# A change to a kernel

A Trainium2 kernel in raw Bass. Each change is traced through the code before it is run; then its result is given, and at the end why.

## The inputs

From the reference program:

~~~python
kernel_name = 'mk_adaln_d1_jaxref_r8_3658cc'
_drawn_inputs = setup_inputs
def setup_inputs(seed: int=0):
    np.random.seed(seed)
    _w = jnp.asarray
    def _L0_attn_setup():
        import jax, jax.numpy as jnp
        import numpy as np
        N_HEAD = 16
        EPS = 1e-06
        def _linear_attention(q, k, v):
            B, H, D = (q.shape[1], q.shape[2], q.shape[3])
            def step(carry, qkv_t):
                S, z = carry
                qt, kt, vt = qkv_t
                S = S + kt[..., :, None] * vt[..., None, :]
                z = z + kt
                num = jnp.einsum('bhi,bhij->bhj', qt, S)
                den = jnp.sum(qt * z, axis=-1, keepdims=True)
                return ((S, z), num / (den + EPS))
            S0 = jnp.zeros((B, H, D, D), q.dtype)
            z0 = jnp.zeros((B, H, D), q.dtype)
            _, y = jax.lax.scan(step, (S0, z0), (q, k, v))
            return y
        key = jax.random.key(seed)
        k1, k2, k3 = jax.random.split(key, 3)
        B, T, C = (2, 256, 128)
        x = jax.random.normal(k1, (B, T, C), dtype=jnp.float32)
        w_attn = jax.random.normal(k2, (C, 3 * C), dtype=jnp.float32) * 0.02
        w_proj = jax.random.normal(k3, (C, C), dtype=jnp.float32) * 0.02
        return {'x': x, 'w_attn': w_attn, 'w_proj': w_proj}
    _L0_attn_in = _L0_attn_setup()
    def _L0_ffn_setup():
        import jax, jax.numpy as jnp
        import numpy as np
        D = 128
        H = 512
        E = 8
        B, N = (2, 256)
        key = jax.random.key(seed)
        ks = jax.random.split(key, 5)
        x = jax.random.normal(ks[0], (B, N, D), dtype=jnp.float32)
        W1 = jax.random.normal(ks[1], (E, D, H), dtype=jnp.float32) / np.sqrt(D)
        W2 = jax.random.normal(ks[2], (E, H, D), dtype=jnp.float32) / np.sqrt(H)
        Wg = jax.random.normal(ks[3], (D, E), dtype=jnp.float32) / np.sqrt(D)
        bg = jax.random.normal(ks[4], (E,), dtype=jnp.float32) * 0.01
        return {'x': x, 'W1': W1, 'W2': W2, 'Wg': Wg, 'bg': bg}
    _L0_ffn_in = _L0_ffn_setup()
    _L0_c = _w((lambda *s: np.random.randn(*s).astype(np.float32) * 0.05)(2, 128))
    _L0_wmod = _w((lambda *s: np.random.randn(*s).astype(np.float32) * 0.05)(128, 6 * 128) * 128 ** (-0.5))
    _d = {'L0_attn_x': _L0_attn_in['x'], 'L0_attn_w_attn': _L0_attn_in['w_attn'], 'L0_attn_w_proj': _L0_attn_in['w_proj'], 'L0_ffn_W1': _L0_ffn_in['W1'], 'L0_ffn_W2': _L0_ffn_in['W2'], 'L0_ffn_Wg': _L0_ffn_in['Wg'], 'L0_ffn_bg': _L0_ffn_in['bg'], 'L0_c': _L0_c, 'L0_wmod': _L0_wmod}
    _x0 = _d['L0_attn_x']
    _d['L0_attn_x'] = jax.random.normal(jax.random.fold_in(jax.random.key(seed), 1), (2, 2048, 128), dtype=_x0.dtype)
    del _x0
    return _d
def setup_inputs(seed=0):
    import zlib
    import numpy as np
    out = dict(_drawn_inputs(seed))
    spreads = {}
    factors = {'L0_attn_w_attn': 8.0, 'L0_attn_w_proj': 8.0, 'L0_ffn_bg': 3.051}
    for name, (base, spread) in spreads.items():
        noise = np.random.default_rng([zlib.crc32(name.encode()), seed]).standard_normal(out[name].shape)
        drawn = base * np.exp(spread * noise) if base else spread * noise
        out[name] = jnp.asarray(drawn.astype(out[name].dtype))
    for name, factor in factors.items():
        out[name] = (out[name] * factor).astype(out[name].dtype)
    return out
~~~

## The kernel

This version passes the check below. Parts that the changes do not touch are left out, as marked.

~~~python
from contextlib import ExitStack
import concourse.bass as bass
from concourse import mybir
F32 = mybir.dt.float32
I32 = mybir.dt.int32
ALU = mybir.AluOpType
ACT = mybir.ActivationFunctionType
AX = mybir.AxisListType
B, T, C = 2, 2048, 128
HEADS, HD = 16, 8
E, HID = 8, 512
P = 128
NT = B * T // P
GT = 4
HEAD, TAIL = slice(0, 2 * GT), slice(2 * GT, NT)
FIRST, LAST = (0, 1), (2, 3)
G = NT // GT
L = 64
HC = HID // P
SLOT_TILES = NT + E - 1
EXPERT_TILES = NT + 1
REGION = EXPERT_TILES * P
CHUNKS = GT * P // L
QUADS = 4
ROW = 3 * C + 8
NO_TOKEN = 8192
RING = 6
WBUFS = 3
ROUNDS = -(-SLOT_TILES // RING)
EARLY = GT * (G - 2) - (E - 1)
OPEN = -(-EARLY // RING)
TURN_AT, LOGITS_AT, RANK_AT, SCATTER_AT = 4, 5, 6, 6
EPS = 1e-5
DEN_EPS = 1e-6
MOD_MIN = 0.25
def wait_ge(eng, sem, value):
    if not isinstance(value, int) or value > 0:
        eng.wait_ge(sem, value)
class Count:
    def __init__(self, eng, sem, before=0):
        self.eng, self.sem, self.before, self.n = eng, sem, before, 0
    def link(self, *instructions):
        for ins in instructions:
            if ins is not None:
                self.n += 1
                ins.then_inc(self.sem, 1)
        self.eng.wait_ge(self.sem, self.before + self.n)
def build(nc, x, w_attn, w_proj, w1, w2, wg, bg, c, wmod, out):
    sorted_rows = nc.dram_tensor("sorted_rows", ((E * EXPERT_TILES + 1) * P, ROW), F32, kind="Internal").ap()
    with ExitStack() as ctx:
        def sb(name, shape, dt=F32):
            return ctx.enter_context(nc.sbuf_tensor(name, shape, dt))
        def sem(name):
            return ctx.enter_context(nc.semaphore(name))
# ... lines 55 to 69 left out
        sa_col = sb("sa_col", [P, B])
        ca1_col = sb("ca1_col", [P, B])
        mod_bc = sb("mod_bc", [P, B, 4, C])
        gate_a = sb("gate_a", [P, B, 2, C])
        gate_s = sb("gate_s", [P, B, 2, C])
        ident = sb("ident", [P, P])
        ones = sb("ones", [P, P])
        zeros = sb("zeros", [P, ROW])
        upper = sb("upper", [P, P])
        block = sb("block", [P, P])
        block_b = sb("block_b", [P, B, 4 * HD])
        quad_head = sb("quad_head", [P, QUADS])
        causal = sb("causal", [P, QUADS, L])
        iota_tok = sb("iota_tok", [1, E, NT])
        iota_tile = sb("iota_tile", [1, ROUNDS * RING, E])
        prefer = sb("prefer", [P, GT, E])
        stats = sb("stats", [P, NT, 6])
        mean = sb("mean", [P, NT])
        var = sb("var", [P, NT])
        diff = sb("diff", [P, NT])
        root = sb("root", [P, NT])
        rstd, shift = sb("rstd", [P, NT]), sb("shift", [P, NT])
        minus_half = sb("minus_half", [P, GT])
        stats2 = sb("stats2", [P, GT, 6])
        mean2, diff2, var2, guess2, newton2, rstd2 = (
# ... lines 95 to 101 left out
        q_t = [sb(f"q_t{n}", [P, GT * P]) for n in range(2)]
        k_t = [sb(f"k_t{n}", [P, GT * P]) for n in range(2)]
        k_q = [sb(f"k_q{n}", [P, QUADS, GT * P]) for n in range(2)]
        q_m = [sb(f"q_m{n}", [P, QUADS, GT * P]) for n in range(2)]
        k_n = [sb(f"k_n{n}", [P, CHUNKS, C]) for n in range(2)]
        v_n = [sb(f"v_n{n}", [P, CHUNKS, L]) for n in range(2)]
# ... lines 108 to 161 left out
        bank = [ctx.enter_context(nc.psum_tensor(f"bank{n}", [P, 512], F32)) for n in range(8)]
# ... lines 163 to 165 left out
        LOGIT, RANK, TOTAL = (F0[:, i * GT * E:(i + 1) * GT * E] for i in range(3))
# ... lines 167 to 169 left out
        consts, masks = sem("consts"), sem("masks")
        c_exp_done, c_ready, cols_mm, mod_mm, quad_ready, mod_out, gate_chain, gates_ready = (
            sem(n) for n in ("c_exp_done", "c_ready", "cols_mm", "mod_mm", "quad_ready", "mod_out", "gate_chain",
                             "gates_ready"))
# ... lines 174 to 177 left out
        eq_ready, ek_ready, q_ready, k_ready, qm_ready = (
            sem(n) for n in ("eq_ready", "ek_ready", "q_ready", "k_ready", "qm_ready"))
        v_ready, kn_ready, kq_ready, qz_ready, inv_ready, inv_mm, rden_ready = (
            sem(n) for n in ("v_ready", "kn_ready", "kq_ready", "qz_ready", "inv_ready", "inv_mm", "rden_ready"))
# ... lines 182 to 184 left out
        var2_ready, guess2_ready, norm2_ready, centred, plain_ready = (
            sem(n) for n in ("var2_ready", "guess2_ready", "norm2_ready", "centred", "plain_ready"))
# ... lines 187 to 199 left out
        def close_runs(eng, queue_experts):
            for e in queue_experts:
                row = eng.value_load(tail_i[0:1, e:e + 1], min_val=e * REGION, max_val=e * REGION + NT * P)
                eng.dma_start(sorted_rows[bass.ds(row, P)], zeros[:]).then_inc(closed, 16)
# ... lines 204 to 208 left out
        def _(sp):
# ... lines 210 to 217 left out
            def tile_of(n):
                return sp.value_load(t_row_i[0:1, n:n + 1] if isinstance(n, int) else t_row_i[0:1, bass.ds(n, 1)],
                                     min_val=0, max_val=E * EXPERT_TILES)
            def fetch(tile, row, there):
                sp.dma_start(row, sorted_v[bass.ds(tile, 1)].rearrange("o p c -> p (o c)")).then_inc(there, 16)
            def load(n, ring):
                tile = tile_of(n)
                if not isinstance(n, int) or n >= RING * OPEN:
                    sp.wait_ge(yrow_ready, n - RING + 1)
                fetch(tile, slot_row[ring], row_in[ring])
# ... lines 228 to 253 left out
        def _(pool):
            chain = Count(pool, pool_chain)
            chain.link(nc.gpsimd.memset(zeros[:], 0.0))
            pool.dma_start(sorted_v[E * EXPERT_TILES], zeros[:]).then_inc(scattered[1], 16)
            chain.link(nc.gpsimd.memset(ident[:], 0.0))
            nc.gpsimd.affine_select(out=ident[:], in_=ident[:], compare_op=ALU.not_equal, fill=1.0, base=0,
# ... lines 260 to 267 left out
            nc.gpsimd.affine_select(out=bl, in_=bl, compare_op=ALU.is_ge, fill=0.0, base=HD - 1,
                                    pattern=[[HD, HEADS], [0, HD]], channel_multiplier=-1).then_inc(masks, 1)
            chain.link(nc.gpsimd.memset(causal[:], 1.0))
            for half in range(2):
                rows = slice(L * half, L * half + L)
                nc.gpsimd.affine_select(out=causal[rows], in_=causal[rows], compare_op=ALU.is_ge, fill=0.0, base=0,
                                        pattern=[[0, QUADS], [1, L]], channel_multiplier=-1).then_inc(masks, 1)
                pool.wait_ge(masks, 2 + half)
            for n in range(2):
                nc.gpsimd.memset(v_m[n][:], 0.0).then_inc(masks, 1)
            for n in range(2):
                nc.gpsimd.memset(k_q[n][:], 0.0).then_inc(masks, 1)
            for n in range(2):
                nc.gpsimd.memset(k_n[n][:], 0.0).then_inc(masks, 1)
            for n in range(2):
                chain.link(nc.gpsimd.memset(row_buf[n][:, :, 3 * C:ROW], 0.0))
# ... lines 284 to 287 left out
            nc.gpsimd.iota(iota_tok[:], pattern=[[0, E], [P, NT]], base=0, channel_multiplier=0,
                           allow_small_or_imprecise_dtypes=True).then_inc(masks, 1)
            nc.gpsimd.iota(iota_tile[:], pattern=[[1, ROUNDS * RING], [0, E]], base=0, channel_multiplier=0,
                           allow_small_or_imprecise_dtypes=True).then_inc(masks, 1)
            nc.gpsimd.iota(prefer[:], pattern=[[0, GT], [-1, E]], base=E, channel_multiplier=0,
                           allow_small_or_imprecise_dtypes=True).then_inc(masks, 1)
            nc.gpsimd.iota(counts[:], pattern=[[REGION, E], [0, GT + 1]], base=0, channel_multiplier=0,
                           allow_small_or_imprecise_dtypes=True).then_inc(masks, 1)
            nc.gpsimd.iota(region[:], pattern=[[REGION, E]], base=0, channel_multiplier=0,
                           allow_small_or_imprecise_dtypes=True).then_inc(masks, 1)
            for j in range(RING):
                chain.link(nc.gpsimd.memset(eights[:, j:j + 1], float(E ** j)))
            chain.link(nc.gpsimd.memset(done_e[:], 0.0))
            chain.link(nc.gpsimd.memset(minus_half[:], -0.5))
            chain.link(nc.gpsimd.memset(carry[:], 1.0))
            nc.gpsimd.memset(carry[:, :, 0:1], 0.0).then_inc(masks, 1)
            gates = Count(pool, gate_chain)
            pool.wait_ge(var_ready, 2)
            nc.gpsimd.tensor_tensor(root[:, TAIL], var[:, TAIL], minus_half[:, 0:1].broadcast_to([P, NT - 2 * GT]), ALU.pow
                                    ).then_inc(root_ready, 1)
            pool.wait_ge(probs_ready, 2)
            for b in range(B):
                g_in = mod_bc[:, b, 0:4:3, :]
# ... lines 311 to 314 left out
                gates.link(nc.gpsimd.tensor_tensor(g_in, gate_a[:, b], gate_s[:, b], ALU.mult))
            pool.wait_ge(wproj_in, 16)
            for b in range(B):
                last = nc.gpsimd.tensor_tensor(wproj_b[:, b], wproj[:], mod_bc[:, b, 0], ALU.mult)
# ... lines 319 to 321 left out
            for n in range(2):
                nc.gpsimd.tensor_copy(row_buf[n][:, :, 2 * C:3 * C].rearrange("p (b s) c -> p b s c", b=B),
                                      mod_bc[:, :, 3, :].unsqueeze(2).broadcast_to([P, B, 2, C])
                                      ).then_inc(gate_rows, 1)
            def route_root(r):
                pool.wait_ge(var2_ready, r + 1)
                nc.gpsimd.tensor_tensor(guess2[:], var2[:], minus_half[:], ALU.pow).then_inc(guess2_ready, 1)
            def route_norm(r, par):
                ready = r + 1 if isinstance(r, int) else pool.to_reg(r + 1)
                x1, h2 = row_buf[par][:, :, C:2 * C], row_buf[par][:, :, 0:C]
                pool.wait_ge(masks, 2)
                pool.wait_ge(norm2_ready, ready)
                nc.gpsimd.tensor_tensor(h2, x1, mean2[:].unsqueeze(2).broadcast_to([P, GT, C]), ALU.subtract
                                        ).then_inc(centred, 1)
                pool.wait_ge(masks, 2)
                pool.wait_ge(centred, ready)
                nc.gpsimd.tensor_tensor(h2, h2, rstd2[:].unsqueeze(2).broadcast_to([P, GT, C]), ALU.mult
                                        ).then_inc(plain_ready, 1)
            def route_scatter(r, par):
                there = r + 1 if isinstance(r, int) else pool.to_reg(r + 1)
                pool.wait_ge(gate_rows, 2)
                pool.wait_ge(slots_ready, there)
                for t in range(GT):
                    pool.indirect_dma_start(sorted_rows,
                                            bass.IndirectOffsetOnAxis(ap=slot_i[par][:, t:t + 1], axis=0),
                                            row_buf[par][:, t, :], None).then_inc(scattered[par], 16)
            def route(r, par):
                route_root(r)
                route_norm(r, par)
                route_scatter(r, par)
            with pool.Fori(0, G // 2 - 1) as k:
                route(2 * k, 0)
                route(2 * k + 1, 1)
            route_root(G - 2)
            route_norm(G - 2, 0)
            route_root(G - 1)
            route_scatter(G - 2, 0)
            def rows_out(n, ring):
                ready = n + 1 if isinstance(n, int) else pool.to_reg(n + 1)
                pool.wait_ge(gate_rows, 2)
                pool.wait_ge(yrow_ready, ready)
                pool.indirect_dma_start(out_rows, bass.IndirectOffsetOnAxis(ap=slot_token[ring][:], axis=0),
                                        y_row[ring], None, bounds_check=B * T - 1, oob_is_err=False
                                        ).then_inc(row_out[ring], 16)
            for n in range(RING * OPEN):
                if n == SCATTER_AT:
                    route_scatter(G - 1, 1)
                rows_out(n, n % RING)
            with pool.Fori(OPEN, ROUNDS - 1) as k:
                for ring in range(RING):
                    rows_out(RING * k + ring, ring)
# ... lines 373 to 375 left out
        def _(act):
# ... lines 377 to 382 left out
            nc.scalar.activation(c_exp[:], c_col[:], ACT.Exp, scale=-1.0).then_inc(c_exp_done, 1)
            def front_norm(f):
                if not isinstance(f, int) or f:
                    if isinstance(f, int) and f == 2:
                        act.wait_ge(norm_ready, 2)
                    act.wait_ge(xt_mm, f)
                for t in range(GT):
                    n = GT * f + t
                    last = nc.scalar.activation(xhat[:, t:t + 1, :], x_all[:, bass.ds(n, 1), :], ACT.Identity,
                                                bias=shift[:, bass.ds(n, 1)], scale=rstd[:, bass.ds(n, 1)])
                last.then_inc(xhat_ready, 1)
            def front_ht(f):
                act.wait_ge(xt_mm, f + 1)
                for b in range(B):
                    cols = slice(2 * P * b, 2 * P * b + 2 * P)
                    last = nc.scalar.activation(h_t[:, cols], F0[:, cols], ACT.Identity, bias=sa_col[:, b:b + 1],
                                                scale=ca1_col[:, b:b + 1])
                last.then_inc(ht_ready, 1)
            def front_exp(f, chain):
                act.wait_ge(q_mm, f + 1)
                chain.link(nc.scalar.activation(relu_q[:], F1[:], ACT.Relu, scale=-1.0))
                act.wait_ge(q_ready, f)
                nc.scalar.activation(exp_q[:], relu_q[:], ACT.Exp, scale=-1.0).then_inc(eq_ready, 1)
                act.wait_ge(k_mm, f + 1)
                chain.link(nc.scalar.activation(relu_k[:], F2[:], ACT.Relu, scale=-1.0))
                act.wait_ge(k_ready, f)
                nc.scalar.activation(exp_k[:], relu_k[:], ACT.Exp, scale=-1.0).then_inc(ek_ready, 1)
            def masked_q(f, par):
                act.wait_ge(q_ready, f + 1)
                for a in range(QUADS):
                    last = nc.scalar.activation(q_m[par][:, a, :], q_t[par][:], ACT.Copy, scale=quad_head[:, a:a + 1])
                last.then_inc(qm_ready, 1)
            def front_v(f, par):
                act.wait_ge(v_mm, f + 1)
                nc.scalar.activation(v_n[par][:], F0[:].rearrange("p (n c) -> p n c", n=CHUNKS), ACT.Copy)
                for half in range(2):
                    rows = slice(L * half, L * half + L)
                    for a in range(2):
                        at = HD * (2 * half + a)
                        last = nc.scalar.activation(
                            v_m[par][rows, :, a, :].rearrange("p n (q r) -> p n q r", q=QUADS)[:, :, :, at:at + HD],
                            F0[rows].rearrange("p (n q a j) -> p n q a j", n=CHUNKS, q=QUADS, a=2)[:, :, :, a, :],
                            ACT.Copy)
                last.then_inc(v_ready, 1)
                act.wait_ge(k_ready, f + 1)
                for q in range(QUADS):
                    rows = slice(32 * q, 32 * q + 32)
                    last = nc.scalar.activation(k_q[par][rows, q, :], k_t[par][rows, :], ACT.Copy)
                last.then_inc(kq_ready, 1)
            def front_kn(f, par):
                act.wait_ge(kt_mm, f + 1)
                for half in range(2):
                    rows = slice(L * half, L * half + L)
                    last = nc.scalar.activation(
                        k_n[par][rows].rearrange("p n (q h r) -> p n q h r", q=QUADS, h=2)[:, :, :, half, :],
                        F1[rows].rearrange("p (n q r) -> p n q r", n=CHUNKS, q=QUADS), ACT.Copy)
                last.then_inc(kn_ready, 1)
            def front_rden(f, par):
                act.wait_ge(inv_mm, f + 1)
                nc.scalar.activation(rden[par][:], F2[:], ACT.Copy).then_inc(rden_ready, 1)
            def route_turned(r):
                act.wait_ge(h2t_mm, r + 1)
                nc.scalar.activation(h2_t[:], F0[:], ACT.Copy).then_inc(h2t_ready, 1)
            def step(g, par, chain, front=True, norm=True, route=True):
                f, fpar = g + 1, 1 - par
                if front:
                    front_ht(f)
                    front_exp(f, chain)
                    front_v(f, fpar)
                    front_kn(f, fpar)
                if norm:
                    front_norm(f + 1)
                if route:
                    route_turned(g - 1)
                if front:
                    masked_q(f, fpar)
                    front_rden(f, fpar)
            act.wait_ge(var_ready, 1)
            nc.scalar.activation(root[:, HEAD], var[:, HEAD], ACT.Sqrt).then_inc(root_ready, 1)
            act.wait_ge(norm_ready, 1)
            front_norm(0)
            front_ht(0)
            act.wait_ge(quad_ready, 1)
            front_exp(0, chain)
            act.wait_ge(masks, 9)
            masked_q(0, 0)
            front_v(0, 0)
            front_norm(1)
            front_kn(0, 0)
            front_rden(0, 0)
            step(0, 0, chain, route=False)
            before = chain.n
            with act.Fori(0, G // 2 - 2) as k:
                step(2 * k + 1, 1, Count(act, act_chain, before + 4 * k))
                step(2 * k + 2, 0, Count(act, act_chain, before + 4 * k + 2))
            chain.n = before + 2 * (G - 4)
            step(G - 3, 1, chain)
            step(G - 2, 0, chain, norm=False)
            step(G - 1, 1, None, front=False, norm=False)
            nc.scalar.activation(gelu_warm[:], c_col[:, 0:1], ACT.Gelu_apprx_tanh)
            def pick_w1(n, wbuf, code, j):
                wait_ge(act, up_mm, n - WBUFS + 1)
                nc.scalar.activation(w1_cur[wbuf], w1_all[:, bass.ds((code >> (3 * j)) & (E - 1), 1)].rearrange(
                    "p o h -> p (o h)"), ACT.Copy).then_inc(w1c_ready, 1)
            def column(n, par):
                wait_ge(act, up_mm, n - 1)
                act.wait_ge(row_mm, n + 1)
                nc.scalar.activation(h_col[par], turn_bank[par][:, 0:P], ACT.Copy).then_inc(col_ready, 1)
            def hidden(n, par):
                wait_ge(act, down_mm, n - 1)
                act.wait_ge(up_mm, n + 1)
                nc.scalar.activation(gelu[par], up_bank[par][:].rearrange("p (k c) -> p k c", k=HC),
                                     ACT.Gelu_apprx_tanh).then_inc(gelu_ready, 1)
            def load_code(codes, k):
                return act.value_load(codes[0:1, k:k + 1] if isinstance(k, int) else codes[0:1, bass.ds(k, 1)],
                                      min_val=0, max_val=E ** RING - 1)
            act.wait_ge(w1_in, 16)
# ... lines 500 to 536 left out
        def _(dve):
            V = nc.vector
            chain = Count(dve, dve_chain)
            def spread(st, mean, diff, var, chain):
                V.tensor_tensor(diff, st[:, :, 1], st[:, :, 4], ALU.subtract)
                V.tensor_tensor(mean, st[:, :, 1], st[:, :, 4], ALU.add)
                chain.link(V.tensor_tensor(var, st[:, :, 2], st[:, :, 5], ALU.add))
                V.tensor_scalar(mean, mean, 0.5, None, ALU.mult)
                V.tensor_scalar(var, var, 1.0 / C, EPS, ALU.mult, ALU.add)
                chain.link(V.tensor_tensor(diff, diff, diff, ALU.mult))
                return V.scalar_tensor_tensor(out=var, in0=diff, scalar=0.25, in1=var, op0=ALU.mult, op1=ALU.add)
            def newton(rstd, guess, tmp, var, chain):
                chain.link(V.tensor_tensor(tmp, guess, guess, ALU.mult))
                chain.link(V.tensor_tensor(tmp, tmp, var, ALU.mult))
                chain.link(V.tensor_scalar(tmp, tmp, -0.5, 1.5, ALU.mult, ALU.add))
                return V.tensor_tensor(rstd, guess, tmp, ALU.mult)
            def first_spread(groups, tiles):
                for g in groups:
                    dve.wait_ge(x_in[g], 32)
                    for t in range(GT):
                        last = V.bn_stats(stats[:, GT * g + t, :], x_all[:, GT * g + t, :])
                chain.link(last)
                spread(stats[:, tiles, :], mean[:, tiles], diff[:, tiles], var[:, tiles], chain
                       ).then_inc(var_ready, 1)
            def first_rstd(tiles):
                chain.link(newton(rstd[:, tiles], root[:, tiles], diff[:, tiles], var[:, tiles], chain))
                V.scalar_tensor_tensor(out=shift[:, tiles], in0=mean[:, tiles], scalar=-1.0, in1=rstd[:, tiles],
                                       op0=ALU.mult, op1=ALU.mult).then_inc(norm_ready, 1)
# ... lines 565 to 575 left out
            V.tensor_scalar(ca1_col[:], F1[:, B:2 * B], 1.0, None, ALU.add)
            V.tensor_copy(bg_bc[:], F2[:, 0:E])
            dve.wait_ge(root_ready, 1)
            chain.link(V.reciprocal(root[:, HEAD], root[:, HEAD]))
            first_rstd(HEAD)
            dve.wait_ge(masks, 1)
            chain.link(V.tensor_reduce(quad_head[:], block[:].rearrange("p (q a j) -> p a q j", q=QUADS, a=QUADS
                                                                       )[:, :, :, 0], AX.X, ALU.add))
            for b in range(B):
                last = V.tensor_copy(block_b[:, b].rearrange("p (a j) -> p a j", j=HD),
                                     quad_head[:].unsqueeze(2).broadcast_to([P, QUADS, HD]))
            last.then_inc(quad_ready, 1)
            V.memset(den[:, 0:1], 0.0).then_inc(y_ready, 2)
            V.memset(den[:, 1:2], 0.0).then_inc(x1_ready, 1)
            first_spread(range(2, G), TAIL)
            dve.wait_ge(mod_mm, 1)
            for b in range(B):
                last = V.tensor_copy(mod_bc[:, b].rearrange("p k c -> p (k c)"), [S0, S1][b][:])
                last.then_inc(probs_ready, 1)
            dve.wait_ge(masks, 3)
            def front_elu_q(f, par):
                dve.wait_ge(eq_ready, f + 1)
                V.scalar_tensor_tensor(out=q_t[par][:], in0=F1[:], scalar=0.0, in1=exp_q[:], op0=ALU.max,
                                       op1=ALU.add).then_inc(q_ready, 1)
            def front_elu_k(f, par):
                dve.wait_ge(ek_ready, f + 1)
                V.scalar_tensor_tensor(out=k_t[par][:], in0=F2[:], scalar=0.0, in1=exp_k[:], op0=ALU.max,
                                       op1=ALU.add).then_inc(k_ready, 1)
            def first_z_and_rden(chain):
                dve.wait_ge(k_ready, 1)
                for b in range(B):
                    cols = slice(2 * P * b, 2 * P * b + 2 * P)
                    last = V.tensor_tensor_scan(z_t[0][:, cols], ones[:, 0:1].broadcast_to([P, 2 * P]),
                                                k_t[0][:, cols], 0.0, ALU.mult, ALU.add)
                chain.link(last)
                V.tensor_tensor(qz[:], z_t[0][:], q_t[0][:], ALU.mult).then_inc(qz_ready, 1)
                rden_and_slots(0, 0, 0, chain, True, False)
            def core_probs(g, s, b, quads=range(QUADS)):
                wait_ge(dve, y_mm, 4 * g + 2 * s - 1)
                for q in quads:
                    dve.wait_ge(score_mm, 16 * g + 8 * s + 4 * b + q + 1)
                    V.tensor_tensor(probs[:, s, b, q, :], score_bank[q % 2][:, 0:QUADS * L],
                                    causal[:].rearrange("p a t -> p (a t)"), ALU.mult).then_inc(probs_ready, 1)
            def core_state(g, u):
                dve.wait_ge(kv_mm, 4 * g + u + 1)
                V.tensor_tensor(state[:, u % 2].rearrange("p b (h r) -> p b h r", h=2),
                                ST[:, 0:B * 2 * HD].rearrange("p (b r) -> p b r", r=2 * HD).unsqueeze(2).broadcast_to(
                                    [P, B, 2, 2 * HD]),
                                block_b[:].rearrange("p b (h r) -> p b h r", h=2), ALU.mult
                                ).then_inc(state_ready, 1)
            def core_y(g, par, u):
                s, half = u // 2, u % 2
                if u == 0:
                    dve.wait_ge(rden_ready, g + 1)
                dve.wait_ge(y_mm, 4 * g + u + 2)
                r = rden[par][:].rearrange("p (b s h t) -> p b s h t", b=B, s=2, h=2)[:, :, s, half, :]
                V.tensor_tensor(y_n[:, s, :, L * half:L * half + L],
                                y_bank[half][:, 0:2 * L].rearrange("p (b t) -> p b t", b=B), r,
                                ALU.mult).then_inc(y_ready, 1)
            def core_x1(g, par, turn):
                if par:
                    dve.wait_ge(scattered[1], 16 * GT * turn + 16)
                elif not isinstance(g, int) or g:
                    dve.wait_ge(scattered[0], 16 * GT * turn)
                if not isinstance(g, int) or g:
                    V.tensor_scalar(row_buf[par][:, :, 3 * C], row_buf[par][:, :, 3 * C], 4.0 * P, None, ALU.add)
                dve.wait_ge(proj_mm, g + 1)
                V.tensor_tensor(row_buf[par][:, :, C:2 * C], x_all[:, bass.ds(GT * g, GT), :],
                                F0[:].rearrange("p (t c) -> p t c", t=GT), ALU.add).then_inc(x1_ready, 1)
            def route_stats(r, par, chain):
                dve.wait_ge(x1_ready, r + 2)
                for t in range(GT):
                    last = V.bn_stats(stats2[:, t, :], row_buf[par][:, t, C:2 * C])
                if not isinstance(r, int) or r:
                    dve.wait_ge(plain_ready, r)
                chain.link(last)
                spread(stats2[:], mean2[:], diff2[:], var2[:], chain).then_inc(var2_ready, 1)
            def route_newton(r, chain):
                dve.wait_ge(guess2_ready, r + 1)
                newton(rstd2[:], guess2[:], newton2[:], var2[:], chain).then_inc(norm2_ready, 1)
            def route_modulate(r, par, chain, norm=False):
                if norm:
                    for t in range(GT):
# ... lines 659 to 668 left out
            def z_and_argmax(f, par, r, chain, front, route):
                def scan(b):
                    return V.tensor_tensor_scan(z_t[par][:, 2 * P * b:2 * P * b + 2 * P],
                                                ones[:, 0:1].broadcast_to([P, 2 * P]),
                                                k_t[par][:, 2 * P * b:2 * P * b + 2 * P],
                                                z_t[1 - par][:, 2 * P * b + 2 * P - 1:2 * P * b + 2 * P],
                                                ALU.mult, ALU.add)
# ... lines 676 to 679 left out
                if front:
                    dve.wait_ge(k_ready, f + 1)
                chain.link(a if route else None, scan(0) if front else None)
                if route:
# ... lines 684 to 695 left out
            def rden_and_slots(f, r, par, chain, front, route):
# ... lines 697 to 715 left out
                if front:
                    V.tensor_copy(qz[:].rearrange("p (n j) -> p n j", j=HD),
                                  den_inv[:].unsqueeze(2).broadcast_to([P, GT * HEADS, HD])).then_inc(inv_ready, 1)
                if route:
                    chain.link(a)
# ... lines 721 to 725 left out
            LINKS = 3 + 3 + 1 + 7 + 7
            def step(g, par, turn, chain, front=True, route=True):
                f, fpar = g + 1, 1 - par
                n = chain.n
                core_probs(g, 0, 1, LAST)
                if route:
                    route_stats(g - 1, 1 - par, chain)
                core_y(g, par, 0)
                if not front:
                    early_full(chain)
                    core_state(g, 2)
                    core_probs(g, 1, 0, FIRST)
                if route:
                    route_newton(g - 1, chain)
                if front:
                    front_elu_q(f, fpar)
                    front_elu_k(f, fpar)
                    core_state(g, 2)
                    core_probs(g, 1, 0, FIRST)
                core_probs(g, 1, 0, LAST)
                core_y(g, par, 1)
                if route:
                    route_modulate(g - 1, 1 - par, chain)
                core_probs(g, 1, 1, FIRST)
                if not front:
                    early_table(chain)
                core_probs(g, 1, 1, LAST)
                core_state(g, 3)
                z_and_argmax(f, fpar, g - 1, chain, front, route)
                core_y(g, par, 2)
                if front:
                    core_state(g, 4)
                    core_probs(f, 0, 0, FIRST)
                rden_and_slots(f, g - 1, 1 - par, chain, front, route)
                if front:
                    core_probs(f, 0, 0, LAST)
                core_y(g, par, 3)
                if front:
                    core_state(f, 1)
                    core_probs(f, 0, 1, FIRST)
                else:
                    first_w2()
                core_x1(g, par, turn)
                if front and route:
                    assert chain.n - n == LINKS, chain.n - n
# ... lines 771 to 779 left out
            step(0, 0, 0, chain, route=False)
            dve.wait_ge(masks, 15)
            dve.wait_ge(gates_ready, 1)
            before = chain.n
# ... lines 784 to 787 left out
            def early_full(chain):
                chain.link(V.scalar_tensor_tensor(out=cnt[:], in0=place[0:1, :, GT], scalar=-float(P), in1=region[:],
                                                  op0=ALU.add, op1=ALU.subtract))
                chain.link(V.tensor_tensor(r_cmp[:], cnt[:].unsqueeze(2).broadcast_to([1, E, NT]), iota_tok[:],
                                           ALU.is_ge))
                chain.link(V.tensor_reduce(full_e[:], r_cmp[:], AX.X, ALU.add))
                V.tensor_scalar(tiles_e[:], full_e[:], -1.0, float(EXPERT_TILES), ALU.mult, ALU.add)
                chain.link(V.tensor_tensor_scan(full_cum[:], ones[0:1, 0:1].broadcast_to([1, E]), full_e[:], 0.0,
                                                ALU.mult, ALU.add))
# ... lines 797 to 813 left out
            def early_done(chain):
                chain.link(V.tensor_tensor(done_step[:], full_e[:], full_cum[:], ALU.subtract))
                chain.link(V.tensor_scalar(done_step[:], done_step[:], float(EARLY), 0.0, ALU.add, ALU.max))
                chain.link(V.tensor_tensor(done_e[:, 0:E], done_step[:], full_e[:], ALU.min))
                V.tensor_scalar(done_first[:], done_e[:, 0:1], -float(EARLY), None, ALU.add)
                chain.link(V.tensor_tensor(done_step[:], done_e[:, 1:E + 1], done_e[:, 0:E], ALU.subtract))
            def late_rest(chain):
                chain.link(V.tensor_tensor(cnt[:], place[0:1, :, GT], region[:], ALU.subtract))
                chain.link(V.tensor_tensor(r_cmp[:], cnt[:].unsqueeze(2).broadcast_to([1, E, NT]), iota_tok[:],
                                           ALU.is_gt))
                chain.link(V.tensor_reduce(tiles_e[:], r_cmp[:], AX.X, ALU.add))
                chain.link(V.tensor_tensor(tiles_e[:], tiles_e[:], done_e[:, 0:E], ALU.subtract))
                V.scalar_tensor_tensor(out=done_step[:], in0=done_step[:], scalar=float(EXPERT_TILES), in1=tiles_e[:],
                                       op0=ALU.add, op1=ALU.subtract)
                chain.link(V.tensor_tensor_scan(tiles_cum[:], ones[0:1, 0:1].broadcast_to([1, E]), tiles_e[:],
                                                float(EARLY), ALU.mult, ALU.add))
# ... lines 830 to 852 left out
            def load_code(codes, k):
                return dve.value_load(codes[0:1, k:k + 1] if isinstance(k, int) else codes[0:1, bass.ds(k, 1)],
                                      min_val=0, max_val=E ** RING - 1)
            def pick_w2(n, wbuf, code, j):
                wait_ge(dve, down_mm, n - WBUFS + 1)
                V.tensor_copy(w2_cur[wbuf], w2_all[:, bass.ds((code >> (3 * j)) & (E - 1), 1)].rearrange(
                    "p o k c -> p (o k) c")).then_inc(w2c_ready, 1)
            def finish(n, par, ring, bank, k):
# ... lines 861 to 863 left out
                else:
                    row = slot_row[ring]
                    dve.wait_ge(row_in[ring], 16 if isinstance(n, int) and n < RING else 16 * k + 16 - 16 * (OPEN - 1))
                wait_ge(dve, row_out[ring], 16 * k)
                V.tensor_scalar(slot_token[ring][:], row[:, 3 * C:3 * C + 1], float(NO_TOKEN), None, ALU.add)
# ... lines 869 to 874 left out
            def first_w2():
                dve.wait_ge(w2_in, 16)
                dve.wait_ge(early_codes, 1)
                first.extend(load_code(early_code, k) for k in range(OPEN))
                pick_w2(0, 0, first[0], 0)
            def early_slot(n):
                finish(n, n % 2, n % RING, n % WBUFS, n // RING)
                ahead = n + WBUFS
                if ahead < EARLY:
                    pick_w2(ahead, ahead % WBUFS, first[ahead // RING], ahead % RING)
# ... lines 885 to 911 left out
            def experts(k, edge):
                code = load_code(t_code, k)
                for j in range(RING):
                    n = RING * k + j
                    if not edge or n < SLOT_TILES:
                        pick_w2(n, j % WBUFS, code, j)
                    finish(n - 3, (j + 1) % 2, (j - 3) % RING, j % WBUFS, k if j >= 3 else k - 1)
# ... lines 919 to 923 left out
        def _(pe):
# ... lines 925 to 940 left out
            def front_x(f):
                pe.wait_ge(xhat_ready, f + 1)
                pe.wait_ge(v_ready, f)
                if not isinstance(f, int) or f >= 1:
                    pe.wait_ge(x1_ready, f)
                for t in range(GT):
                    last = nc.tensor.transpose(F0[:, t * P:(t + 1) * P], xhat[:, t, :], ident[:])
                last.then_inc(xt_mm, 1)
# ... lines 949 to 960 left out
            def front_kt(f, par):
                pe.wait_ge(k_ready, f + 1)
                eye = ident[:].rearrange("p (q h r) -> p q h r", q=QUADS, h=2)
                for n in range(CHUNKS):
                    for half in range(2):
                        last = mm(F1[L * half:L * half + L, n * L:(n + 1) * L], k_t[par][:, n * L:(n + 1) * L],
                                  eye[:, :, half, :], start=True, stop=True)
                last.then_inc(kt_mm, 1)
            def front_den(f):
                pe.wait_ge(qz_ready, f + 1)
                for t in range(GT):
                    for j in range(4):
                        rows = slice(32 * j, 32 * j + 32)
                        last = mm(F2[rows, HEADS * t:HEADS * t + HEADS], qz[:, t * P + 32 * j:t * P + 32 * j + 32],
                                  block[:].rearrange("p (h j) -> p h j", j=HD)[:, :, 0], start=True, stop=True)
                last.then_inc(den_mm, 1)
            def front_inv(f):
                pe.wait_ge(inv_ready, f + 1)
                for t in range(GT):
                    last = nc.tensor.transpose(F2[:, t * P:(t + 1) * P], qz[:, t * P:(t + 1) * P], ident[:])
                last.then_inc(inv_mm, 1)
            def core_scores(g, par, s, b, quads=range(QUADS)):
                t = 2 * b + s
                if s == 0 and b == 0:
                    pe.wait_ge(qm_ready, g + 1)
                    pe.wait_ge(kq_ready, g + 1)
                for q in quads:
                    pe.wait_ge(probs_ready, 16 * g + 8 * s + 4 * b + q + 1)
                    for n in range(2):
                        tok = t * P + n * L
                        for half in range(2):
                            last = mm(score_bank[q % 2][L * half:L * half + L, 2 * L * n:2 * L * n + 2 * L],
                                      k_q[par][:, q, tok:tok + L], q_m[par][:, 2 * half:2 * half + 2, tok:tok + L],
                                      start=True, stop=True)
                    last.then_inc(score_mm, 1)
            def core_across(g, par, u):
                s, half = u // 2, u % 2
                pe.wait_ge(y_ready, 4 * g + u + 1)
# ... lines 999 to 1002 left out
                for b in range(B):
                    n = 2 * (2 * b + s) + half
                    for q in range(QUADS):
                        last = mm(ST[32 * q:32 * q + 32, 2 * HD * b:2 * HD * (b + 1)],
                                  k_n[par][:, n, 32 * q:32 * q + 32], v_n[par][:, n, 2 * HD * q:2 * HD * (q + 1)],
                                  start=False, stop=True, skip_group_check=True)
                last.then_inc(kv_mm, 1)
                for b in range(B):
                    tok = (2 * b + s) * P + half * L
                    for q in range(QUADS):
                        rows = slice(32 * q, 32 * q + 32)
                        mm(y_bank[half][rows, b * L:b * L + L], state[rows, half, b, :], q_t[par][rows, tok:tok + L],
                           start=(b == 0), stop=False, skip_group_check=True)
            def core_within(g, par, u):
                s, half = u // 2, u % 2
                masked = 2 + 16 * g + 8 * s + 8
                masked = masked if isinstance(masked, int) else pe.to_reg(masked)
                pe.wait_ge(masks, 5)
                pe.wait_ge(probs_ready, masked)
                for b in range(B):
                    for a in range(2):
                        for q in range(QUADS):
                            last = mm(y_bank[half][32 * q:32 * q + 32, b * L:b * L + L],
                                      v_m[par][:, 2 * (2 * b + s) + half, a, 32 * q:32 * q + 32],
                                      probs[:, s, b, q, (2 * half + a) * L:(2 * half + a + 1) * L], start=False,
                                      stop=(a == 1), skip_group_check=True)
                last.then_inc(y_mm, 1)
            def core_proj(g, front, route):
                if route:
                    pe.wait_ge(slots_ready, g)
                elif front:
                    pe.wait_ge(v_ready, g + 2)
                pe.wait_ge(y_ready, 2 + 4 * g + 4)
                for t in range(GT):
                    last = mm(F0[:, t * P:(t + 1) * P], y_n[:, t % 2, t // 2, :], wproj_b[:, t // 2, :],
                              start=True, stop=True)
                last.then_inc(proj_mm, 1)
            def route_turn(r, par, front=False):
                pe.wait_ge(h2_ready, r + 1)
                if front:
                    pe.wait_ge(v_ready, r + 3)
                for t in range(GT):
                    last = nc.tensor.transpose(F0[:, t * P:(t + 1) * P], row_buf[par][:, t, 0:C], ident[:])
                last.then_inc(h2t_mm, 1)
            def route_logits(r):
                pe.wait_ge(h2t_ready, r + 1)
                for t in range(GT):
                    for j in range(4):
                        rows = slice(32 * j, 32 * j + 32)
                        last = mm(LOGIT[rows, t * E:(t + 1) * E], h2_t[:, t * P + 32 * j:t * P + 32 * j + 32], wg_sb[:],
                                  start=True, stop=True)
                last.then_inc(logit_mm, 1)
            def route_rank(r):
                pe.wait_ge(onehot_ready, r + 1)
                hot = onehot[:].rearrange("p n e -> p (n e)")
                for out_of, table in ((RANK, upper), (TOTAL, ones)):
                    for j in range(4):
                        rows = slice(32 * j, 32 * j + 32)
                        last = mm(out_of[rows], table[:, rows], hot, start=True, stop=True)
                last.then_inc(rank_mm, 1)
            def step(g, par, front=True, route=True):
                f, fpar = g + 1, 1 - par
                core_scores(g, par, 0, 1, LAST)
                if front:
                    front_x(f)
                core_within(g, par, 0)
                if front:
                    front_qkv(f)
                core_across(g, par, 1)
                core_scores(g, par, 1, 0, FIRST)
                core_scores(g, par, 1, 0, LAST)
                core_within(g, par, 1)
                if front:
                    front_kt(f, fpar)
                core_across(g, par, 2)
                core_scores(g, par, 1, 1, FIRST)
                if route:
                    route_turn(g - 1, 1 - par, front)
                core_scores(g, par, 1, 1, LAST)
                if route:
                    route_logits(g - 1)
                core_within(g, par, 2)
                core_across(g, par, 3)
                if front:
                    core_scores(f, fpar, 0, 0, FIRST)
                    front_den(f)
                if route:
                    route_rank(g - 1)
                core_within(g, par, 3)
                if front:
                    core_scores(f, fpar, 0, 0, LAST)
                    core_across(f, fpar, 0)
                    core_scores(f, fpar, 0, 1, FIRST)
                    front_inv(f)
                core_proj(g, front, route)
            front_x(0)
            pe.wait_ge(wqkv_in, 16)
            front_qkv(0)
            front_kt(0, 0)
            front_den(0)
            front_inv(0)
            core_scores(0, 0, 0, 0)
            core_across(0, 0, 0)
            core_scores(0, 0, 0, 1, FIRST)
            pe.wait_ge(gates_ready, 1)
            step(0, 0, route=False)
            with pe.Fori(0, G // 2 - 1) as k:
                step(2 * k + 1, 1)
                step(2 * k + 2, 0)
            step(G - 1, 1, front=False)
            def expert_turn(n, ring, k):
                if isinstance(n, int) and RING <= n < RING * OPEN:
                    row = own_row[n - RING]
                    pe.wait_ge(own_in[n - RING], 16)
                else:
                    row = slot_row[ring]
                    pe.wait_ge(row_in[ring], 16 if isinstance(n, int) and n < RING else 16 * k + 16 - 16 * (OPEN - 1))
                wait_ge(pe, col_ready, n - 1)
                nc.tensor.transpose(turn_bank[ring % 2][:, 0:P], row[:, 0:C], ident[:]).then_inc(row_mm, 1)
            def expert_up(n, par, wbuf):
                pe.wait_ge(w1c_ready, n + 1)
                pe.wait_ge(col_ready, n + 1)
                wait_ge(pe, gelu_ready, n - 1)
                for j in range(HC):
                    last = mm(up_bank[par][:, j * P:(j + 1) * P], w1_cur[wbuf][:, j * P:(j + 1) * P], h_col[par],
                              start=True, stop=True)
                last.then_inc(up_mm, 1)
            def expert_down(n, par, wbuf):
                pe.wait_ge(gelu_ready, n + 1)
                pe.wait_ge(w2c_ready, n + 1)
                wait_ge(pe, gated_ready, n - 2)
                for j in range(HC):
                    last = mm(down_bank[wbuf][:, 0:C], gelu[par][:, j, :], w2_cur[wbuf][:, j, :], start=(j == 0),
                              stop=(j == HC - 1))
                last.then_inc(down_mm, 1)
# ... lines 1138 to 1151 left out
            def experts(k, edge):
                for j in range(RING):
                    n = RING * k + j
                    if not edge or n + 2 < SLOT_TILES:
                        expert_turn(n + 2, (j + 2) % RING, k + (j + 2) // RING)
                    if not edge or n + 1 < SLOT_TILES:
                        expert_up(n + 1, (j + 1) % 2, (j + 1) % WBUFS)
                    if not edge or n < SLOT_TILES:
                        expert_down(n, j % 2, j % WBUFS)
# ... lines 1161 to 1163 left out
_INS = ['L0_attn_x', 'L0_attn_w_attn', 'L0_attn_w_proj', 'L0_ffn_W1', 'L0_ffn_W2', 'L0_ffn_Wg', 'L0_ffn_bg', 'L0_c',
        'L0_wmod']
_OUTS = [((2, 2048, 128), 'float32')]
def kernel(**inputs):
# ... lines 1168 to 1173 left out
    for name in _INS:
        a = _np.ascontiguousarray(inputs[name])
        arrays[f"in_{name}_dram"] = a
        args.append(nc.dram_tensor(f"in_{name}_dram", a.shape, _mybir.dt.from_np(a.dtype), kind="ExternalInput").ap())
    for i, (shape, dtype) in enumerate(_OUTS):
        dt = _mybir.dt.from_np(_np.dtype(dtype))
        args.append(nc.dram_tensor(f"out_{i}_dram", shape, dt, kind="ExternalOutput").ap())
# ... lines 1181 to 1185 left out
~~~

## The check

Each version is built for the chip and then run in the instruction-level simulator with its race detector on. The run must end, and the outputs must be finite and agree with the reference within bounds. A version can fail by a data race, a semaphore race, a deadlock, NaN or inf, wrong values, a read of memory that it has not written, or a refusal by the build. The simulator fills memory that was never written with NaN and refuses most reads of bytes that still belong to an earlier tile.

## Change 1, to the kernel above

~~~diff
--- before.py
+++ after.py
@@ -79,6 +79,7 @@
         block = sb("block", [P, P])
         block_b = sb("block_b", [P, B, 4 * HD])
         quad_head = sb("quad_head", [P, QUADS])
+        quad_rows = sb("quad_rows", [P, QUADS])
         causal = sb("causal", [P, QUADS, L])
         iota_tok = sb("iota_tok", [1, E, NT])
         iota_tile = sb("iota_tile", [1, ROUNDS * RING, E])
@@ -345,13 +346,23 @@
                     pool.indirect_dma_start(sorted_rows,
                                             bass.IndirectOffsetOnAxis(ap=slot_i[par][:, t:t + 1], axis=0),
                                             row_buf[par][:, t, :], None).then_inc(scattered[par], 16)
+            def front_kq(f, par):
+                there = f + 1 if isinstance(f, int) else pool.to_reg(f + 1)
+                pool.wait_ge(masks, 7)
+                pool.wait_ge(quad_ready, 2)
+                pool.wait_ge(k_ready, there)
+                for q in range(QUADS):
+                    last = nc.gpsimd.tensor_tensor(k_q[par][:, q, :], k_t[par][:],
+                                                   quad_rows[:, q:q + 1].broadcast_to([P, GT * P]), ALU.mult)
+                    if q % 2:
+                        last.then_inc(kq_ready, 1)
             def route(r, par):
                 route_root(r)
                 route_norm(r, par)
+                front_kq(r + 2, par)
                 route_scatter(r, par)
-            with pool.Fori(0, G // 2 - 1) as k:
-                route(2 * k, 0)
-                route(2 * k + 1, 1)
+            for r in range(G - 2):
+                route(r, r % 2)
             route_root(G - 2)
             route_norm(G - 2, 0)
             route_root(G - 1)
@@ -424,11 +435,13 @@
                             F0[rows].rearrange("p (n q a j) -> p n q a j", n=CHUNKS, q=QUADS, a=2)[:, :, :, a, :],
                             ACT.Copy)
                 last.then_inc(v_ready, 1)
+            def first_kq(f, par):
                 act.wait_ge(k_ready, f + 1)
                 for q in range(QUADS):
                     rows = slice(32 * q, 32 * q + 32)
                     last = nc.scalar.activation(k_q[par][rows, q, :], k_t[par][rows, :], ACT.Copy)
-                last.then_inc(kq_ready, 1)
+                    if q % 2:
+                        last.then_inc(kq_ready, 1)
             def front_kn(f, par):
                 act.wait_ge(kt_mm, f + 1)
                 for half in range(2):
@@ -449,13 +462,16 @@
                     front_ht(f)
                     front_exp(f, chain)
                     front_v(f, fpar)
+                    if not route:
+                        first_kq(f, fpar)
+                if route:
+                    route_turned(g - 1)
+                if front:
+                    masked_q(f, fpar)
                     front_kn(f, fpar)
                 if norm:
                     front_norm(f + 1)
-                if route:
-                    route_turned(g - 1)
-                if front:
-                    masked_q(f, fpar)
+                if front:
                     front_rden(f, fpar)
             act.wait_ge(var_ready, 1)
             nc.scalar.activation(root[:, HEAD], var[:, HEAD], ACT.Sqrt).then_inc(root_ready, 1)
@@ -467,6 +483,7 @@
             act.wait_ge(masks, 9)
             masked_q(0, 0)
             front_v(0, 0)
+            first_kq(0, 0)
             front_norm(1)
             front_kn(0, 0)
             front_rden(0, 0)
@@ -585,6 +602,8 @@
                 last = V.tensor_copy(block_b[:, b].rearrange("p (a j) -> p a j", j=HD),
                                      quad_head[:].unsqueeze(2).broadcast_to([P, QUADS, HD]))
             last.then_inc(quad_ready, 1)
+            V.tensor_reduce(quad_rows[:], block[:].rearrange("p (q a j) -> p q a j", q=QUADS, a=QUADS)[:, :, :, 0],
+                            AX.X, ALU.add).then_inc(quad_ready, 1)
             V.memset(den[:, 0:1], 0.0).then_inc(y_ready, 2)
             V.memset(den[:, 1:2], 0.0).then_inc(x1_ready, 1)
             first_spread(range(2, G), TAIL)
@@ -983,7 +1002,7 @@
                 t = 2 * b + s
                 if s == 0 and b == 0:
                     pe.wait_ge(qm_ready, g + 1)
-                    pe.wait_ge(kq_ready, g + 1)
+                    pe.wait_ge(kq_ready, 2 * g + 2 if 3 in quads else 2 * g + 1)
                 for q in quads:
                     pe.wait_ge(probs_ready, 16 * g + 8 * s + 4 * b + q + 1)
                     for n in range(2):
@@ -1016,7 +1035,6 @@
             def core_within(g, par, u):
                 s, half = u // 2, u % 2
                 masked = 2 + 16 * g + 8 * s + 8
-                masked = masked if isinstance(masked, int) else pe.to_reg(masked)
                 pe.wait_ge(masks, 5)
                 pe.wait_ge(probs_ready, masked)
                 for b in range(B):
@@ -1106,9 +1124,8 @@
             core_scores(0, 0, 0, 1, FIRST)
             pe.wait_ge(gates_ready, 1)
             step(0, 0, route=False)
-            with pe.Fori(0, G // 2 - 1) as k:
-                step(2 * k + 1, 1)
-                step(2 * k + 2, 0)
+            for g in range(1, G - 1):
+                step(g, g % 2)
             step(G - 1, 1, front=False)
             def expert_turn(n, ring, k):
                 if isinstance(n, int) and RING <= n < RING * OPEN:
~~~

### Trace

1. Hunks in order.
- New SBUF `quad_rows` [P, 4].
- Pool gains `front_kq`: four `tensor_tensor` into `k_q[par]`, with `kq_ready` +1 after q=1 and after q=3. `route` calls it between norm and scatter, and the Pool Fori becomes `for r in range(G - 2)`.
- ACT's k_q copy moves from `front_v` to `first_kq`, which increments twice.
- ACT `step` order becomes ht, exp, v, (first_kq), turned, masked_q, kn, norm, rden. A call `first_kq(0, 0)` is added.
- DVE adds the reduce into `quad_rows`, with `quad_ready` +1.
- PE waits `kq_ready` 2g+2 or 2g+1, the `to_reg` goes, and the PE Fori is unrolled.

2. Mask values. `block` views as `p q a j` with j=0, and X reduces over a. Entry [p, q] sums the four head columns of quad q, and p belongs to exactly one head, so `quad_rows[p, q]` is 1 for p in 32q..32q+31 and 0 elsewhere. The output shape is [P, 4]. The old result was a copy of rows 32q..32q+31 over memset zeros, so the product equals it exactly. `k_t` is max(k,0) + exp of a nonpositive value, hence finite, and zero times it is 0.

3. Who writes `quad_rows` before Pool reads it? `dve.wait_ge(masks, 1)` covers `block`. DVE increments `quad_ready` to 1 on `block_b` and to 2 on the new reduce. ACT's wait for 1 is met by the earlier instruction of the same FIFO engine, and `quad_head` was linked before that. Pool waits for 2, which closes this read.

4. Operand legality. `k_q`, `k_t` and `quad_rows` are all SBUF, so GpSimd touches no PSUM. Shapes are [P, 512] on all three, the mask by broadcast, as `minus_half` is already used. The new tensor holds 16 bytes a partition, which is small.

5. Trips. NT=32, GT=4, G=8. Pool runs r=0..5, giving f=2..7, with parity r%2 = f%2. ACT covers f=0 (start) and f=1 (`step(0, 0, chain, route=False)`). ACT steps 1..6 have route true and skip `first_kq`. Every group is produced once. `kq_ready` is 2, 4, then 6 after f=2, and 16 after f=7. PE group 7 waits 15 for FIRST and 16 for LAST. Group 0 uses the full range, contains 3, and waits 2.

6. Can Pool's increments satisfy a wait meant for ACT's? Pool f=2 waits `k_ready` 3. DVE increments that in step 1, after `core_probs(1, 0, 1, LAST)` has waited `score_mm` 16+4+2+1=23. PE reached those scores only past `kq_ready` 4. So values 3 and 4 come from ACT before Pool may add 5.

7. Is q=0 complete when q=1 increments? The Trainium skill's GPSIMD page says that instructions are no barrier between cores, but each core finishes its own share in turn, and completion of q=1 needs all eight. A core therefore finished q=0 first. Nothing in `front_kq` reads partitions that another core wrote in the instruction before: h2 and k_q are different buffers. The `k_q` memsets are covered by `pool.wait_ge(masks, 7)`: block 1, causal 2 and 3, v_m 4 and 5, k_q 6 and 7.

8. Does Pool overwrite `k_q[par]` while PE still reads group f-2? For f=2, score 23 implies that the 16 scores of group 0 completed, as matmuls complete in order. For f=7, `k_ready` 8 follows `core_probs(6, 0, 1, LAST)`, beyond all of group 5. Reuse after ACT's writes is covered by the same path: f=3 into `k_q[1]` follows group 2 scores, hence group 1.

9. Does DVE overwrite `k_t[par]` while Pool reads it? `front_elu_k(f+2)` runs in step f+1 after the score waits of group f+1. PE passed `kq_ready` 2f+2 for group f earlier, in `core_scores(f, fpar, 0, 0, LAST)`, which has s=0 and b=0. Pool's q=3 had completed. The early `kq_ready` 2f+1 guards only q=0,1, and the quads read then are 0 and 1.

10. Could Pool's new wait lock up? Route r=0: `var2_ready` 1 and `norm2_ready` 1 come in DVE step 1, then `front_elu_k(2)` gives `k_ready` 3 in that step, right after newton. `plain_ready` is incremented before `front_kq`, so the later DVE `route_modulate(0)` is not held. `exp_k` comes from ACT `front_exp`, ahead of any ACT route wait. PE needs `kq_ready` 5 only near the end of step 1, and the slots that `route_scatter` awaits come at the end too. Middle r=3 has the same form with step 4. At r=5 `k_ready` 8 comes in step 6; then `route_root(6)` awaits DVE step 7.

11. Could ACT's new order lock up? `route_turned(g-1)` now precedes `front_kn(f)`. PE issues `route_turn(g-1)` after `front_kt(f)` and `core_across(g, 2)`; its printed waits are `h2_ready` g and `v_ready` f+1, and `front_v` is already issued. `masked_q(f)` waits `q_ready` f+1, from mid step. `front_kn` waits `kt_mm` f+1, issued before `route_turn`. PE first reads `k_n[fpar]` in `core_across(f, fpar, 0)`, after all these. `front_rden` stays last, behind `inv_mm`.

12. What did the old order imply that the new one loses? `qm_ready` and `h2t_ready` used to follow `front_kn`. The read of `k_n` in `core_across` may rest on `kn_ready`, but its lines 999 to 1002 are left out; that cannot be decided from the page. The other F1 hazard is closed in `step`: PE `front_x(f+1)` waits `xhat_ready` f+2, and there `front_norm(f+1)` still follows `front_kn(f)`, so F1 is read before `front_qkv(f+1)` rewrites it.

13. Did `kq_ready` formerly vouch for `front_v`? For f≥2 it now comes from Pool. `masked_q(f)` follows `front_v(f)` on ACT's FIFO, and `core_scores` also waits `qm_ready` g+1, so v_m and v_n are written before later `core_across` and `core_within`. For f=0, `first_kq` still follows `front_v`; for f=1 both do.

14. Unrolled loops. PE g=1..6 has parity g%2, matching the old 2k+1 with 1 and 2k+2 with 0. `masked` is a Python int for every g. `front_x` still takes its `x1_ready` wait for f≥1. Pool's `route_norm` and `route_scatter` take their int branches. ACT's chain still gains two links a step from `front_exp`, so `before + 4 * k` holds; DVE's LINKS is untouched because the new reduce is not linked.

15. Weighing. No printed line shows a fault. The riskiest new access is Pool's rewrite of `k_q[par]` against PE's reads, closed by `pool.wait_ge(k_ready, there)` through DVE's `score_mm` wait. The remaining doubt is the unseen guard on `k_n`. The version is expected to pass.

Verdict before the run: it passes the check (chance of passing: 86 in 100).

### Result

The version passed the check. It also gave the right result on a Trainium2 chip.

## Why change 1 passed

A near version failed with a data race:

~~~text
RaceCondition: Serialization hazard (Pool instruction with Q7 core 2 reading SBUF partitions 32-47 then Pool instruction with Q7 core 0 reading SBUF partitions 32-47): the earlier instruction is Pool instruction #60 and engine Pool is only synchronized with Pool instructions through #59 when the current instruction issues; two Q7 cores both reading, or both writing, the same 16 SBUF partitions at the same time can corrupt data and hang the Pool engine (seen on trn2 hardware). Make the Pool engine wait for the earlier instruction's completion before it issues the current one.
Earlier instruction:
[cut]
~~~

From that version to this one (the hunks that bear on the fault; 3 others are left out):

~~~diff
--- before.py
+++ after.py
@@ -80,4 +80,5 @@
         block_b = sb("block_b", [P, B, 4 * HD])
         quad_head = sb("quad_head", [P, QUADS])
+        quad_rows = sb("quad_rows", [P, QUADS])
         causal = sb("causal", [P, QUADS, L])
         iota_tok = sb("iota_tok", [1, E, NT])
@@ -349,9 +350,11 @@
                 there = f + 1 if isinstance(f, int) else pool.to_reg(f + 1)
                 pool.wait_ge(masks, 7)
+                pool.wait_ge(quad_ready, 2)
                 pool.wait_ge(k_ready, there)
                 for q in range(QUADS):
-                    rows = slice(32 * q, 32 * q + 32)
-                    last = nc.gpsimd.tensor_copy(k_q[par][rows, q, :], k_t[par][rows, :])
-                last.then_inc(kq_ready, 1)
+                    last = nc.gpsimd.tensor_tensor(k_q[par][:, q, :], k_t[par][:],
+                                                   quad_rows[:, q:q + 1].broadcast_to([P, GT * P]), ALU.mult)
+                    if q % 2:
+                        last.then_inc(kq_ready, 1)
             def route(r, par):
                 route_root(r)
@@ -600,4 +603,6 @@
                                      quad_head[:].unsqueeze(2).broadcast_to([P, QUADS, HD]))
             last.then_inc(quad_ready, 1)
+            V.tensor_reduce(quad_rows[:], block[:].rearrange("p (q a j) -> p q a j", q=QUADS, a=QUADS)[:, :, :, 0],
+                            AX.X, ALU.add).then_inc(quad_ready, 1)
             V.memset(den[:, 0:1], 0.0).then_inc(y_ready, 2)
             V.memset(den[:, 1:2], 0.0).then_inc(x1_ready, 1)
~~~

The riskiest spot is Pool's neighbouring instructions. In the near version each copy covered `rows = slice(32 * q, 32 * q + 32)`, for both `k_q` and `k_t`. Q7 cores are counted from the operand's start partition, so at q=1 core 0 reads partitions 32-47. In a preceding full-height instruction, those partitions belong to core 2. The message names exactly this pair and says Pool was synchronized only through #59. Instruction #60 is likely the multiply by `rstd2` in `route_norm`, which no printed Pool wait covers before the copies; the message does not name it.

The rule comes from the message: two Q7 cores reading, or both writing, the same 16 partitions at once can corrupt data and hang Pool. For such a pair, a wait on the earlier instruction's completion or an explicit drain is required.

The passing line `nc.gpsimd.tensor_tensor(k_q[par][:, q, :], k_t[par][:],` starts at partition 0 and spans 128, like both `route_norm` instructions. Core k therefore keeps partitions 16k to 16k+15 throughout, and each core takes its own shares in turn. The 0/1 columns of `quad_rows` now do the row selection, and `pool.wait_ge(quad_ready, 2)` orders their read. The start-64 `affine_select` on `causal` is followed by `pool.wait_ge(masks, 2 + half)`, so it is complete before Pool goes on.

The trace in hindsight. The forecast was right. Step 7 came closest to deciding it: it used per-core order and asked about a read of partitions another core had written. It never compared start partitions, nor two cores both reading the same partitions, which is the near version's fault. Step 4 noted the full [P, 512] shapes without drawing that point. The counts hold on recount: masks 7, `kq_ready` 2, 4, 6 and 16, group 7 waits 15 and 16, `k_ready` 3 and 8. Step 12 left the guard on `k_n` open because the lines of `core_across` are left out; the simulator run reported no race there, and the correct chip result is only one run's evidence.

To carry over. When work on partition slices moves to Pool, compare each operand's start partition with that of the Pool instructions before it. Where the ranges overlap and both instructions read or both write them, different starts can give the same 16 partitions to different Q7 cores, which needs a completion wait, an explicit drain, or operands with the same start partition, such as full-height ones.
